# A change to a kernel

A Trainium2 kernel in raw Bass. Each change is traced through the code before it is run; then its result is given, and at the end why.

## The inputs

From the reference program:

~~~python
kernel_name = 'mk_flamingo_gated_d2_seqx_r8_9332f6'
~~~

The reference program's inputs, by name, type and shape:

~~~text
x: float32 [16, 128, 128]
ctx_512: float32 [16, 77, 64]
g_xattn: float32 [2]
g_ffn: float32 [2]
L0_xattn_Wq: float32 [128, 128]
L0_xattn_Wkv: float32 [256, 64]
L0_xattn_Wo: float32 [128, 128]
L0_ffn_gate_w: float32 [128, 8]
L0_ffn_w1: float32 [8, 128, 512]
L0_ffn_w2: float32 [8, 512, 128]
L1_xattn_Wq: float32 [128, 128]
L1_xattn_bq: float32 [128]
L1_xattn_Wk: float32 [64, 128]
L1_xattn_bk: float32 [128]
L1_xattn_Wv: float32 [64, 128]
L1_xattn_bv: float32 [128]
L1_xattn_Wo: float32 [128, 128]
L1_xattn_bo: float32 [128]
L1_ffn_Wr: float32 [8, 128]
L1_ffn_br: float32 [8]
L1_ffn_W1: float32 [8, 512, 128]
L1_ffn_b1: float32 [8, 512]
L1_ffn_W2: float32 [8, 128, 512]
L1_ffn_b2: float32 [8, 128]
L1_ffn_gamma: float32 [128]
L1_ffn_beta: float32 [128]
~~~

## The kernel

This version passes the check below. Parts that the changes do not touch are left out, as marked.

~~~python
from contextlib import ExitStack
import concourse.bass as bass
from concourse import mybir
F32 = mybir.dt.float32
I32 = mybir.dt.int32
U32 = mybir.dt.uint32
BF16 = mybir.dt.bfloat16
ALU = mybir.AluOpType
ACT = mybir.ActivationFunctionType
AX = mybir.AxisListType
P = 128
B = 16
D = 128
# ... lines 14 to 17 left out
HD = D // H
# ... lines 19 to 22 left out
SCALE = HD ** -0.5
# ... lines 24 to 26 left out
ROW = D + 1 + 8
NT = 39
UN = 4
G = 4
NC = 3
KC = 27
KS = 25
SL = 32
M = G * SL
# ... lines 36 to 41 left out
class Step:
    def __init__(self, c, i=None):
        self.c, self.i = c, i
    def back(self, n):
        return Step(self.c - n, self.i)
    def at(self, mult, add=0):
        v = self.c * mult + add
        return v if self.i is None else self.i * (UN * mult) + v
    def lap(self, n, mult, add=0):
        v = (self.c // n) * mult + add
        return v if self.i is None else self.i * (UN // n * mult) + v
    def slot(self, n):
        return self.c % n
class Stage:
    def __init__(self, sem, n, every=1, base=0):
        self.sem, self.n, self.every, self.base = sem, n, every, base
    def wait(self, eng, b, k=None):
        v = b.lap(self.every, self.n, self.base + (self.n if k is None else k))
        if not isinstance(v, int) or v > self.base:
            eng.wait_ge(self.sem, v)
class Ring:
# ... lines 63 to 67 left out
    def wait(self, eng, b):
        r = b.slot(UN)
        v = b.lap(UN, self.per, self.per + self.done[r])
        if not isinstance(v, int) or v > self.done[r]:
            eng.wait_ge(self.sems[r], v)
def pipeline(eng, n, lead, deep, step):
    for s in range(n + deep):
        step(Step(s))
def build(nc, a, out):
    ctx = ExitStack()
    with ctx:
        def sb(name, shape, dt=F32):
            return ctx.enter_context(nc.sbuf_tensor(name, shape, dt))
        def sem(name):
            return ctx.enter_context(nc.semaphore(name))
        x = sb("x", [P, B * D])
        xfa = sb("xfa", [P, B, ROW])
# ... lines 85 to 106 left out
        xn = [sb(f"xn{r}", [P, D]) for r in range(2)]
        xnT = sb("xnT", [P, T])
        stats = [sb(f"stats{r}", [P, 6]) for r in range(2)]
        mv = sb("mv", [P, UN, 2])
        rstd = sb("rstd", [P, 4, 2])
        mx = [sb(f"mx{r}", [P, H]) for r in range(2)]
# ... lines 113 to 119 stand in the diff
        oh = sb("oh", [P, 4, E])
        mb = sb("mb", [P, 2, E], BF16)
        cum = sb("cum", [P, E], BF16)
        gap = sb("gap", [P, B])
        gexp = sb("gexp", [P, B])
        gden = sb("gden", [P, B])
        w01 = sb("w01", [P, B * 2])
        w01g = sb("w01g", [P, B * 2])
        rk = sb("rk", [P, 2, E])
# ... lines 129 to 155 left out
        ob = [sb(f"ob{r}", [P, 2, D]) for r in range(UN)]
# ... lines 157 to 163 left out
        ident = sb("ident", [P, P])
# ... lines 165 to 167 left out
        less = sb("less", [P, G, SL], BF16)
        keep = sb("keep", [M, NC, G * HD])
        keep_v = sb("keep_v", [M, NC, G, G * HD])
        of_head = sb("of_head", [P, 7 * G])
        rows = sb("rows", [P, G, G])
        mask = sb("mask", [P, G])
        wide = sb("wide", [P, 512], BF16)
# ... lines 175 to 186 left out
        zero_row = sb("zero_row", [P, ROW])
        g_in = sb("g_in", [P, 4])
        tg = sb("tg", [P, 4])
# ... lines 190 to 210 left out
        banks = ctx.enter_context(nc.psum_tensor("banks", [P, 8 * 512], F32))
        bank = [banks[:, 512 * i:512 * (i + 1)] for i in range(8)]
        xg_dram = nc.dram_tensor("xg_rows", [E * REGION, ROW], F32, kind="Internal").ap()
        o_dram = [nc.dram_tensor(f"o_rows{l}", [NPAIR + NT * P, D], F32, kind="Internal").ap() for l in range(2)]
        ld = {k: sem("ld_" + k) for k in
              ("x0", "x1", "x2", "x3", "ctx", "w0", "g0", "w1", "wa1", "wa2", "wb1", "wb2", "bias")}
# ... lines 217 to 223 stand in the diff
        def tell(eng, name):
            eng.sem_inc(told[name], 1)
        def hear(eng, name):
            eng.wait_ge(told[name], 1)
        def say(ins, name):
            ins.then_inc(told[name], 1)
        counts = {e: 0 for e in own}
        def linker(eng, name):
            def link(ins):
                counts[name] += 1
                ins.then_inc(own[name], 1)
                eng.wait_ge(own[name], counts[name])
            return link
# ... lines 237 to 249 stand in the diff
        l_nrm, l_gam, l_res = sem("l_nrm"), sem("l_gam"), sem("l_res")
        l_store, l_bet = sem("l_store"), sem("l_bet")
        def rings(name, per, n):
            sems = [sem(f"{name}{r}") for r in range(UN)]
            return [Ring(sems, per, l * n) for l in range(2)]
        s_xg = rings("s_xg", 16, NT)
        s_os = rings("s_os", 16, NT)
        s_ob = rings("s_ob", 32, B)[0]
# ... lines 258 to 263 left out
        def seq(b):
            return slice(b.c * D, (b.c + 1) * D)
        def live(b):
            return 0 <= b.c < B
        def steps(step, more=lambda s: None):
            for s in range(B + 2):
                step(Step(s))
# ... lines 271 to 280 left out
        def live_pair(b):
            return b.c % 2 == 1 and live(b)
        def chosen(s):
            if s.c >= B:
                return THIRD if s.c == B else None
            return s.back(6) if live_pair(s.back(6)) else None
        def placed(s):
            if s.c > B:
                return THIRD
            return s.back(7) if live_pair(s.back(7)) else None
        LAST, PRIOR, THIRD, FOURTH = Step(B - 1), Step(B - 3), Step(B - 5), Step(B - 7)
        LOGITS, COUNT = 2 * T, 2 * T + 2 * E
# ... lines 293 to 312 left out
        def _(sp):
# ... lines 314 to 336 left out
            def attention():
                S = layers[1]
                for c in range(B):
                    s = Step(c)
                    S["cmb"].wait(sp, s.back(UN))
                    for k in range(2):
                        sp.dma_start(ob[s.slot(UN)][:, k, :], o_dram[0][k * NTOK + c * T:k * NTOK + (c + 1) * T, :])\
                            .then_inc(s_ob[s.slot(UN)], 16)
            def load_tiles(l):
# ... lines 346 to 351 left out
                def tile(t):
# ... lines 353 to 358 left out
                    sp.dma_start(xg[t.slot(UN)][:, :], xg_dram[bass.ds(r, P), :]).then_inc(s_xg[l][t.slot(UN)], 16)
# ... lines 360 to 362 left out
            for e in range(E):
                sp.dma_start(xg_dram[e * REGION:e * REGION + P, :], zero_row[:, :]).then_inc(s_zero, 16)
# ... lines 365 to 369 left out
            layers[1]["ex"].wait(sp, Step(B - 1))
# ... lines 371 to 388 left out
        def _(pool):
            link = linker(pool, "pool")
            def fill(out_, pattern, base, mult, keep=ALU.not_equal, value=1.0):
                link(pool.affine_select(out=out_, in_=out_, compare_op=keep, fill=value, base=base,
                                        pattern=pattern, channel_multiplier=mult))
            def iota(out_, pattern, base, mult):
                pool.iota(out_, pattern=pattern, base=base, channel_multiplier=mult,
                          allow_small_or_imprecise_dtypes=True).then_inc(own["pool"], 1)
                counts["pool"] += 1
            link(pool.memset(wide[:, :], 1.0))
            tell(pool, "wide")
            link(pool.memset(ident[:, :], 0.0))
            fill(ident[:, :], [[-1, P]], 0, 1)
            tell(pool, "ident")
            link(pool.memset(rows[:, :, :], 1.0))
            fill(rows[:, :, :], [[-HD, G], [-32, G]], 0, 1, ALU.is_ge, 0.0)
            fill(rows[:, :, :], [[HD, G], [32, G]], HD - 1, -1, ALU.is_ge, 0.0)
            link(pool.memset(zero_row[:, :], 0.0))
            tell(pool, "rows")
            link(pool.memset(keep[:, :, :], 1.0))
            for lo, hi, first in ((0, 1, 0), (1, NC, KC - KS)):
                part_ = keep[:, lo:hi, :].rearrange("p c (j d) -> p c j d", j=G)
                fill(part_, [[0, hi - lo], [-SL, G], [0, HD]], -first, 1, ALU.is_ge, 0.0)
                fill(part_, [[0, hi - lo], [SL, G], [0, HD]], KC - 1, -1, ALU.is_ge, 0.0)
            link(pool.tensor_copy(keep_v[:, :, :, :], keep[:, :, :].unsqueeze(2).to_broadcast([M, NC, G, G * HD])))
            link(pool.memset(kz[:, :, :, :].rearrange("p b c (j k) -> p (b c j) k", j=G)[:, :, KC:SL], 0.0))
            tell(pool, "keep")
            link(pool.memset(mhalf[:, :], -0.5))
            link(pool.tensor_copy(identb[:, :], ident[:, :]))
            pair = ident[:, :].rearrange("p (g a j) -> p g a j", g=G, a=8)
# ... lines 419 to 421 left out
            link(pool.tensor_tensor(four, pair[:, :, 0, :], pair[:, :, 1, :], ALU.add))
            link(pool.tensor_tensor(two, four[:, 0:2, :], four[:, 2:4, :], ALU.add))
            link(pool.tensor_tensor(one, two[:, 0, :], two[:, 1, :], ALU.add))
            link(pool.memset(less[:, :, :], 0.0))
            link(pool.tensor_scalar(less[:, :, 0:KC], one.unsqueeze(2).to_broadcast([P, G, KC]), -1.0, None, ALU.mult))
            for r in range(2):
                link(pool.memset(mxp[r][:, :], 0.0))
            tell(pool, "less")
            def constants():
# ... lines 431 to 447 left out
                link(pool.tensor_copy(xfa[:, :, D], tok[:, :]))
                tell(pool, "consts")
            def rsqrt(stage_, b, out_, tmp, var, exp_):
                apart(pool)
                pool.tensor_scalar(tmp, var, EPS, None, ALU.add).then_inc(stage_.sem, 1)
                stage_.wait(pool, b, 1)
                pool.tensor_tensor(out_, tmp, exp_, ALU.pow).then_inc(stage_.sem, 1)
            def attention(l):
                S = layers[l]
                def scatter(b, j, ks=(0, 1)):
                    at = b.c - 1 + j
                    for k in ks:
                        pool.indirect_dma_start(
                            out=xg_dram, in_=xfa[:, at, :], in_offset=None,
                            out_offset=bass.IndirectOffsetOnAxis(ap=slots[:, at, k:k + 1], axis=0),
                        ).then_inc(s_sc[b.c // 2 % 2], 16)
                def counted(b):
                    cu = S["cu"]
                    S["rk"].wait(pool, b)
                    pool.tensor_tensor(cum[:, :], cum[:, :], mb[:, 0, :], ALU.add).then_inc(cu.sem, 1)
                    cu.wait(pool, b, 1)
                    pool.tensor_tensor(cum[:, :], cum[:, :], mb[:, 1, :], ALU.add).then_inc(cu.sem, 1)
                def placed_rows(b):
                    S["f4"].wait(pool, b)
                    S["f2"].wait(pool, b)
# ... lines 473 to 492 stand in the diff
                        two = mv[:, s.slot(UN):s.slot(UN) + 2, :]
                        S["ln1"].wait(pool, of)
                        S["xn"].wait(pool, s.back(1))
                        rsqrt(rs, of, r_, eps_, two[:, :, 1], mhalf[:, 0:2])
                        rs.wait(pool, of, 2)
                        pool.tensor_tensor(q_, two[:, :, 0], r_, ALU.mult).then_inc(rs.sem, 1)
                        rs.wait(pool, of, 3)
                        pool.tensor_scalar(nq, q_, -1.0, None, ALU.mult).then_inc(rs.sem, 1)
                    if placed(s):
                        counted(placed(s))
                    for b, js in ((b8, (0,)), (b9, (1,))):
                        if live_pair(b) and s.c < B:
# ... lines 505 to 522 left out
            def scatter_tiles(l):
                S = layers[l]
                def tile(t):
# ... lines 526 to 528 left out
                    pool.indirect_dma_start(
                        out=o_dram[l], in_=o_sb[t.slot(UN)][:, :], in_offset=None,
                        out_offset=bass.IndirectOffsetOnAxis(ap=ids[t.slot(UN)][:, :], axis=0),
                    ).then_inc(s_os[l][t.slot(UN)], 16)
# ... lines 533 to 543 left out
            def finish(b):
                pool.wait_ge(l_nrm, b + 1)
                pool.tensor_tensor(nrm[:, b, :], nrm[:, b, :], gam[:, :], ALU.mult).then_inc(l_gam, 1)
                if b not in L_ADDS:
                    pool.wait_ge(l_gam, b + 1)
                    pool.tensor_tensor(res[:, b, :], nrm[:, b, :], x[:, b * D:(b + 1) * D], ALU.add).then_inc(l_res, 1)
            pool.wait_ge(l_bet, 1)
            for n, (lo, hi) in enumerate(L_GROUPS):
                eps_, r_ = (lrs[:, k, lo:hi] for k in range(2))
                pool.wait_ge(l_mv, hi)
                pool.tensor_scalar(eps_, lmv[:, lo:hi, 1], EPS, None, ALU.add).then_inc(l_rs, 1)
# ... lines 555 to 561 left out
        def _(pe):
# ... lines 563 to 565 left out
            def tr(out_, in_, n, idn=ident):
                return pe.transpose(out_, in_, idn[0:n, 0:n])
            def unread(o, n):
                for _ in range(n):
                    mm(o, wide[:, 0:P], wide[:, 0:o.shape[1]])
# ... lines 571 to 573 left out
            def vals(l, b, o):
                cols = wv[l][:, :].rearrange("p (g j d) -> p g j d", g=G, j=G)
                for c in range(NC):
                    rows32 = ctxT[:, b * KL + c * KS:b * KL + c * KS + SL]
                    for j in range(G):
                        ins = mm(o[SL * j:SL * (j + 1), c * G * HD:(c + 1) * G * HD], rows32, cols[:, :, j, :])
# ... lines 580 to 582 left out
            def both_hear(*names):
                for n in names:
                    hear(pe, n)
            def set_up():
                hear(pe, "wide")
                unread(bank[1][:, :], 10)
                hear(pe, "ident")
# ... lines 590 to 625 left out
            def attention(l):
# ... lines 627 to 634 left out
                def upper_scores(b):
# ... lines 636 to 639 left out
                    if l == 1 and b.c == 0:
                        hear(pe, "gate1S")
# ... lines 642 to 648 left out
                def scores(b):
                    S["mx"].wait(pe, b)
                    S["qe"].wait(pe, Step(min(b.c + 1, B - 1)))
                    for c in range(NC):
                        for g in range(G):
                            rows32 = slice(32 * g, 32 * g + 32)
                            mm(score_bank(g)[0:M, c * T:(c + 1) * T], kz[rows32, b.c, c, :],
                               q_s[b.slot(2)][rows32, :], c == 0, False)
                def turn_max(b):
                    S["mp"].wait(pe, b)
                    if l == 0 and b.c == 0:
                        hear(pe, "less")
                    tr(bank[3][:, W:W + T // 2].bitcast(BF16), mxp[b.slot(2)][:, :], P, identb)\
                        .then_inc(S["mt"].sem, 1)
                def less_max(b):
                    S["mtc"].wait(pe, b)
                    for g in (2, 3, 0, 1):
                        rows32 = slice(32 * g, 32 * g + 32)
                        mm(score_bank(g)[0:M, 0:NC * T], less[rows32, :, :],
# ... lines 668 to 675 left out
                def values(b, o):
                    for c in range(NC):
                        for g in range(G):
                            ins = mm(o[32 * g:32 * g + 32, 0:T], v_s[:, b.c, c, 32 * g:32 * g + 32],
                                     probs[b.slot(2)][g][:, c * T:(c + 1) * T], c == 0, c == NC - 1)
                    ins.then_inc(S["pv"].sem, 1)
                def more_values(s):
                    if late_batch(s.c) is not None:
                        if late_batch(s.c) == VE:
                            hear(pe, "kzd0_2")
                        pe.wait_ge(v_kept, late_batch(s.c))
                        if chosen(s):
                            S["f3"].wait(pe, chosen(s), 1)
                        if placed(s):
                            S["f4"].wait(pe, placed(s), 1)
                        vals(0, late_batch(s.c), bank[7][:, 288:])
                def weights(b):
                    for c in range(NC):
                        for g in range(G):
                            ins = mm(bank[6][32 * g:32 * g + 32, T:2 * T], keep[:, c, :],
                                     probs[b.slot(2)][g][:, c * T:(c + 1) * T], c == 0, c == NC - 1)
                    ins.then_inc(S["pv"].sem, 1)
                def logits(b, o):
                    if b.c == 1:
                        pe.wait_ge(ld["g0"], 16 * 3)
                    S["c2"].wait(pe, b)
                    S["f3"].wait(pe, b.back(2), 1)
                    for j in range(2):
                        ins = mm(o[:, LOGITS + E * j:LOGITS + E * (j + 1)], xfT[:, j * P:(j + 1) * P], gate[l][:, :])
                    ins.then_inc(S["lg"].sem, 1)
# ... lines 706 to 711 left out
                def turn_rows(b, o):
                    S["f2"].wait(pe, b)
                    for j in range(2):
                        ins = tr(o[:, j * P:(j + 1) * P], xfa[:, b.c - 1 + j, 0:D], P)
                    ins.then_inc(S["t2"].sem, 1)
                def ranks(b, s):
                    S["f3"].wait(pe, b, 7)
                    S["cu"].wait(pe, b.back(2))
                    S["f4"].wait(pe, b.back(2), 1)
                    if live_pair(s.back(5)):
                        S["c2"].wait(pe, s.back(5))
                    if l == 0 and b.c == 1:
                        hear(pe, "consts")
# ... lines 725 to 729 left out
                    mm(r1, onesb[:, :], cum[:, :], False, True).then_inc(S["rk"].sem, 1)
                def step(s):
                    b1, b2, b3, b4, b5 = (s.back(n) for n in (1, 2, 3, 4, 5))
                    if live(b2):
                        if b2.c == 0:
                            upper_scores(b2)
                        lower_scores(b2)
# ... lines 737 to 747 stand in the diff
                        logits(THIRD, bank[7])
                    if live(b2):
                        turn_max(b2)
                        scores(b2)
                        less_max(b2)
                    if live(s):
                        S["xn"].wait(pe, s)
                        tr(bank[4][:, NC * T:NC * T + P], xn[s.slot(2)][:, :], P).then_inc(S["t1"].sem, 1)
                    if live(b3):
                        project(b3)
                    if live_pair(b5) and s.c < B:
                        if placed(s):
                            S["f4"].wait(pe, placed(s), 1)
# ... lines 761 to 765 left out
                    if live_pair(b4):
                        if l == 0:
                            pe.wait_ge(v_kept, min(s.c + 1, B))
                        if chosen(s):
                            S["f3"].wait(pe, chosen(s), 1)
                        if placed(s):
                            S["f4"].wait(pe, placed(s), 1)
                        turn_rows(b4, bank[7])
                    if live(b1) and b1.c > 0:
                        upper_scores(b1)
                def tail():
                    weighted(LAST)
                    weights(LAST)
# ... lines 779 to 781 left out
                    if l == 0:
                        pe.wait_ge(ld["w1"], 16 * len(LATE))
                        tr(bank[1][:, 0:E], wr_nat[:, :], E)
                        say(tr(bank[1][:, E:E + FC * E], b1_in[:, :], FC * E), "gate1")
# ... lines 786 to 792 left out
                    ranks(PRIOR, Step(B - 1))
# ... lines 794 to 801 left out
                    ranks(LAST, Step(B - 1))
# ... lines 803 to 805 left out
                    if l == 0:
                        S["f4"].wait(pe, LAST, 1)
# ... lines 808 to 815 left out
            def experts(l):
                S = layers[l]
                e_reg = [pe.alloc_register(f"expert{l}_{k}") for k in range(UN)]
                def load_expert(t):
                    apart(pe)
                    pe.reg_load(e_reg[t.slot(UN)], r_exp[0:1, bass.ds(t.at(1), 1)])
                def expert_of(t):
                    return pe.snap(e_reg[t.slot(UN)], min_val=0, max_val=(E - 1) * F)
                def step(s):
                    t1, t2 = s.back(1), s.back(2)
                    if tile_live(s):
                        s_xg[l].wait(pe, s)
                        S["xtc"].wait(pe, s.back(1))
                        tr(bank[0][:, 0:P], xg[s.slot(UN)][:, 0:D], P).then_inc(S["xt"].sem, 1)
                        load_expert(s)
                    if tile_live(t1):
                        S["xtc"].wait(pe, t1)
                        S["act"].wait(pe, t1.back(2))
                        bk = bank[1 + t1.slot(2)]
                        S["wc"].wait(pe, t1)
                        for c in range(FC):
                            ins = mm(bk[:, c * P:(c + 1) * P], w1s[t1.slot(2)][:, c * P:(c + 1) * P],
                                     xgT[t1.slot(2)][:, :])
                        ins.then_inc(S["m1"].sem, 1)
                    if tile_live(t2):
                        S["oc"].wait(pe, t2.back(2))
                        if l == 0 and t2.c == 0:
                            pe.wait_ge(v_kept, B + 4)
                        bk, e2 = bank[5 + t2.slot(2)], expert_of(t2)
                        for c in range(FC):
                            S["act"].wait(pe, t2, c + 1)
                            ins = mm(bk[:, 0:D], hidT[t2.slot(2)][:, c * P:(c + 1) * P],
# ... lines 848 to 851 left out
            for l in range(2):
# ... lines 853 to 857 left out
                hear(pe, f"tiles{l}")
                if l == 0:
                    for g in range(3):
                        hear(pe, f"kza1_{g}")
# ... lines 862 to 864 left out
                if l == 0:
                    for b in range(8):
                        vals(1, b, bank[3 + b // 4][:, b % 4 * NC * G * HD:])
                    S["oc"].wait(pe, Step(NT - 1))
                    unread(bank[0][:, :], 30)
        @block.scalar
        def _(act):
# ... lines 872 to 874 left out
            def masked(l, g, js, src, half=""):
                hear(act, f"k{l}_{g}{half}")
                r = k_rows(g)
                for j in js:
                    dst, n = k_of(r, j)
                    link(act.activation(dst, windows(src[:, :], n), ACT.Identity,
                                        scale=mask[:, j:j + 1], bias=zero_row[:, 0:1]))
                tell(act, f"kza{l}_{g}")
            def set_up():
                for g in range(3):
                    hear(act, f"ctxT{g}")
# ... lines 886 to 888 left out
                say(act.activation(tg[:, :], g_in[:, :], ACT.Tanh), "tg")
                hear(act, "rows")
                hear(act, "mask")
                masked(0, 0, (0, 1), bank[5], "a")
            def more(l):
                def first(s):
                    if s == 0:
                        hear(act, "woT")
                        say(copy(wo[0][:, :], bank[3][:, 0:P]), "woS")
# ... lines 898 to 904 left out
            def attention(l):
                S = layers[l]
                def exps(b, g, n):
                    S["st"].wait(act, b, n)
                    act.activation(probs[b.slot(2)][g][:, :], bank[(4, 5, 0, 1)[g]][0:M, 0:NC * T], ACT.Exp)\
                        .then_inc(S["ex"].sem, 1)
                def normed(s):
                    S["rs1"].wait(act, Step(s.c | 1))
                    S["t1"].wait(act, s.back(2))
                    r = s.slot(2)
                    act.activation(xn[r][:, :], x[:, seq(s)], ACT.Identity, scale=rstd[:, 1, r:r + 1],
                                   bias=rstd[:, 3, r:r + 1]).then_inc(S["xn"].sem, 1)
                def copied(b, o):
                    S["lg"].wait(act, b.back(2))
# ... lines 919 to 924 stand in the diff
                        S["q"].wait(act, b1)
                        S["st"].wait(act, b3)
                        if l == 0:
                            ins = act.activation(q_s[b1.slot(2)][:, :], bank[5][:, NC * T:NC * T + P], ACT.Copy, scale=SCALE)
                        else:
                            ins = act.activation(q_s[b1.slot(2)][:, :], bank[5][:, NC * T:NC * T + P], ACT.Identity,
                                                 scale=SCALE, bias=bqs[:, :])
                        ins.then_inc(S["qe"].sem, 1)
                    if live(s) and s.c != 1:
                        normed(s)
                    if live(b2):
# ... lines 936 to 941 stand in the diff
                        if live(s):
                            S["t1"].wait(act, s)
                        exps(b2, 0, 3)
                        exps(b2, 1, 4)
                    if live(s):
                        S["t1"].wait(act, s)
                        S["q"].wait(act, b1)
                        copy(xnT[:, :], bank[4][:, NC * T:NC * T + P]).then_inc(S["c1"].sem, 1)
                    if live_pair(b4):
                        S["t2"].wait(act, b4)
                        copied(b4, bank[7])
                def tail():
# ... lines 954 to 958 left out
                    S["t2"].wait(act, LAST)
                    copied(LAST, bank[6])
                    if l == 0:
                        masked(1, 1, range(G), bank[4])
                        masked(1, 2, range(G), bank[0])
                        hear(act, "gate1")
                        copy(gate[1][:, :], bank[1][:, 0:E])
                        say(copy(b1_cols[:, :], bank[1][:, E:E + FC * E]), "gate1S")
# ... lines 967 to 969 left out
                    hear(act, f"gap{l}")
                    say(act.activation(gexp[:, :], gap[:, :], ACT.Exp), f"gexp{l}")
                    if l == 0:
                        act.activation(preload[:, 0:1], zero_row[:, 0:1], ACT.Gelu_apprx_tanh)
                return step, tail
            def experts(l):
# ... lines 976 to 978 left out
                def step(s):
                    if tile_live(s):
                        S["xt"].wait(act, s)
                        S["m1"].wait(act, s.back(2))
                        copy(xgT[s.slot(2)][:, :], bank[0][:, 0:P]).then_inc(S["xtc"].sem, 1)
                    t = s.back(1)
                    if tile_live(t):
                        S["m1"].wait(act, t)
                        S["m2"].wait(act, t.back(2))
                        bk, hid = bank[1 + t.slot(2)], hidT[t.slot(2)]
                        if l == 0:
                            act.activation(hid[:, :], bk[:, :], func).then_inc(S["act"].sem, FC)
                        else:
                            act.reg_load(c_reg[t.slot(UN)], r_col[0:1, bass.ds(t.at(1), 1)])
                            e4 = act.snap(c_reg[t.slot(UN)], min_val=0, max_val=(E - 1) * FC)
                            for c in range(FC):
                                act.activation(hid[:, c * P:(c + 1) * P], bk[:, c * P:(c + 1) * P], func,
                                               bias=b1_cols[:, bass.ds(e4 + c, 1)]).then_inc(S["act"].sem, 1)
                return step
            set_up()
# ... lines 999 to 1004 stand in the diff
                if l == 1:
                    hear(act, "cols")
                    hear(act, "gate1S")
                pipeline(act, NT, 8, 1, experts(l))
                if l == 0:
                    act.activation(preload[:, 1:2], zero_row[:, 0:1], ACT.Exp)
            for n, (lo, hi) in enumerate(L_GROUPS):
                act.wait_ge(l_nq, n + 1)
                for b in range(lo, hi):
                    act.activation(nrm[:, b, :], mix[:, b, :], ACT.Identity, scale=lrs[:, 1, b:b + 1],
                                   bias=lrs[:, 3, b:b + 1]).then_inc(l_nrm, 1)
        @block.vector
        def _(_dve):
# ... lines 1018 to 1023 left out
            def masked(g, js, src, half=""):
                hear(dve, f"k0_{g}{half}")
                r = k_rows(g)
                for j in js:
                    dst, n = k_of(r, j)
                    link(dve.tensor_scalar(dst, windows(src[:, :], n), mask[:, j:j + 1], None, ALU.mult))
                tell(dve, f"kzd0_{g}")
            def values_kept(b, src):
                dve.tensor_tensor(v_s[:, b, :, :].rearrange("p c (g j d) -> p (c g) j d", g=G, j=G),
                                  src[:, 0:NC * G * HD].rearrange("p (q d) -> p q d", d=HD).unsqueeze(2)
                                  .to_broadcast([M, NC * G, G, HD]),
                                  keep_v[:, :, :, :].rearrange("p c g (j d) -> p (c g) j d", j=G), ALU.mult)\
                    .then_inc(v_kept, 1)
            def set_up():
# ... lines 1038 to 1041 left out
                tell(dve, "ones")
                hear(dve, "wT")
# ... lines 1044 to 1046 left out
                tell(dve, "w")
                hear(dve, "rows")
                link(dve.tensor_reduce(mask[:, :], rows[:, :, :], AX.X, ALU.max))
                tell(dve, "mask")
            def more(l):
                def first(s):
                    if s == 0:
                        masked(0, (2, 3), bank[0], "d")
                        hear(dve, "keep")
# ... lines 1056 to 1066 left out
            def late():
                link(dve.tensor_copy(bo_3[0:1, :], bo_in[0:1, :]))
                for p in (slice(32, 33), slice(64, 65)):
                    link(dve.tensor_copy(bo_hi[p, 0, :], bo_in[p, :]))
                    link(dve.tensor_tensor(bo_res[p, :], bo_in[p, :], bo_hi[p, 0, :], ALU.subtract))
                    if p.start == 32:
                        link(dve.tensor_copy(bo_3[p, :], bo_res[p, :]))
                    else:
                        link(dve.tensor_copy(bo_hi[p, 1, :], bo_res[p, :]))
                        link(dve.tensor_tensor(bo_3[p, :], bo_res[p, :], bo_hi[p, 1, :], ALU.subtract))
                link(dve.tensor_scalar(bqs[:, :], bq[:, :], SCALE, None, ALU.mult))
                link(dve.tensor_scalar(gam[:, :], gam[:, :], tg[:, 3:4], None, ALU.mult))
                link(dve.tensor_scalar(bet[:, :], bet[:, :], tg[:, 3:4], None, ALU.mult))
                tell(dve, "late")
            def norm_stats(stage_, b, src, st_, mv_, k0):
                apart(dve)
                dve.bn_stats(st_, src).then_inc(stage_.sem, 1)
                stage_.wait(dve, b, k0 + 1)
                apart(dve)
                dve.bn_aggr(mv_, st_).then_inc(stage_.sem, 1)
            def attention(l):
                S = layers[l]
# ... lines 1089 to 1101 stand in the diff
                    S["rs1"].wait(dve, Step((n.c | 1) - UN))
                    norm_stats(S["ln1"], n, x[:, seq(n)], stats[n.slot(2)][:, :], mv[:, n.slot(UN), :], 0)
                def maxima(b):
                    r = b.slot(2)
                    S["mp"].wait(dve, b.back(2))
                    for n, g in enumerate((2, 0)):
                        S["sc"].wait(dve, b, 2 * n + 2)
# ... lines 1109 to 1116 left out
                    if l == 0 and b.c == 0:
                        hear(dve, "less")
                    dve.tensor_copy(hi, m).then_inc(S["mp"].sem, 1)
                    S["mp"].wait(dve, b, 1)
                    dve.tensor_tensor(by_group(mxp[r], G), m, hi, ALU.subtract).then_inc(S["mp"].sem, 1)
                def read_logits(b, o):
                    f3, raw = S["f3"], o[:, LOGITS:LOGITS + 2 * E].rearrange("p (j e) -> p j e", j=2)
                    S["lg"].wait(dve, b)
                    if l == 0:
                        dve.tensor_copy(lg[:, :, :], raw).then_inc(f3.sem, 1)
                    else:
                        dve.tensor_tensor(lg[:, :, :], raw, bc3(br[:, :], 2), ALU.add).then_inc(f3.sem, 1)
                def choose(b):
                    f3, first = S["f3"], b.c - 1
                    taken_ = xfa[:, first:first + 2, D + 1:D + 3].bitcast(U32)
                    if l == 0 and b.c == 1:
                        hear(dve, "consts")
                    f3.wait(dve, b, 1)
                    for j in range(2):
                        dve.max(top[:, first + j, :], lg[:, j, :]).then_inc(f3.sem, 1)
                    f3.wait(dve, b, 3)
                    for j in range(2):
                        dve.max_index(xfa[:, first + j, D + 1:D + 9].bitcast(U32), top[:, first + j, :], lg[:, j, :])\
                            .then_inc(f3.sem, 1)
                    f3.wait(dve, b, 5)
                    S["f4"].wait(dve, b.back(2))
                    ohv = oh[:, :, :].rearrange("p (j k) e -> p j k e", k=2)
                    dve.tensor_tensor(ohv, iota8[:, :].unsqueeze(1).unsqueeze(1).to_broadcast([P, 2, 2, E]),
                                      taken_.unsqueeze(3).to_broadcast([P, 2, 2, E]), ALU.is_equal).then_inc(f3.sem, 1)
                    f3.wait(dve, b, 6)
                    S["cu"].wait(dve, b.back(2))
                    dve.tensor_tensor(mb[:, :, :], ohv[:, :, 0, :], ohv[:, :, 1, :], ALU.add).then_inc(f3.sem, 1)
                def read_ranks(b):
                    S["rk"].wait(dve, b)
                    dve.tensor_tensor(rk[:, :, :], bank[7][:, 272:288].rearrange("p (j e) -> p j e", j=2),
                                      bc3(regoff[:, :], 2), ALU.add).then_inc(S["f4"].sem, 1)
                def place(b):
                    f4, c = S["f4"], b.c
                    f4.wait(dve, b, 1)
                    dve.tensor_tensor(pick[:, :, :].rearrange("p (j k) e -> p k j e", k=2),
                                      oh[:, :, :].rearrange("p (j k) e -> p k j e", k=2),
                                      rk[:, :, :].unsqueeze(1).to_broadcast([P, 2, 2, E]), ALU.mult)\
                        .then_inc(f4.sem, 1)
                    f4.wait(dve, b, 2)
                    with nc.allow_low_precision(reason="row numbers, exact in float32 and int32"):
                        dve.tensor_reduce(slots[:, c - 1:c + 1, :].rearrange("p j k -> p (j k)"), pick[:, :, :],
                                          AX.X, ALU.add).then_inc(f4.sem, 1)
                def divided(b, o):
# ... lines 1165 to 1170 left out
                    dve.tensor_tensor(ons[:, :], o[:, 0:T], den[:, :], ALU.mult).then_inc(rc.sem, 1)
                def residual(b):
                    S["wo"].wait(dve, b)
                    dve.scalar_tensor_tensor(x[:, seq(b)], bank[6][:, 2 * T:3 * T], tg[:, l:l + 1], x[:, seq(b)],
                                             ALU.mult, ALU.add).then_inc(S["x2"].sem, 1)
                def row_stats(b):
# ... lines 1177 to 1182 stand in the diff
                        f1.wait(dve, b, j + 1)
                        dve.bn_aggr(fmv[:, j, :], fstats[:, j, :]).then_inc(f1.sem, 1)
                def step(s):
                    b2, b3 = s.back(2), s.back(3)
                    if s.c == 0:
                        stats_of(s)
                        stats_of(Step(1))
                    if live(b2):
                        maxima(b2)
                    if live(b3):
                        S["pv"].wait(dve, b3)
                        divided(b3, bank[6])
                    if placed(s):
                        if chosen(s):
                            S["lg"].wait(dve, chosen(s))
# ... lines 1198 to 1203 left out
                    if l == 0 and late_batch(s.c - 1) is not None:
                        dve.wait_ge(v_made, late_batch(s.c - 1) + 1)
                        if live_pair(s.back(5)):
                            S["c2"].wait(dve, s.back(5))
                        values_kept(late_batch(s.c - 1), bank[7][:, 288:])
                    if live(Step(s.c + 2)):
                        stats_of(Step(s.c + 2))
                    if live(b3):
                        if l == 0 and b3.c == 0:
                            hear(dve, "tg")
                        residual(b3)
                    if live_pair(b3):
                        row_stats(b3)
# ... lines 1217 to 1223 stand in the diff
                def tail():
                    divided(LAST, bank[5])
                    S["lg"].wait(dve, PRIOR)
                    read_logits(PRIOR, bank[7])
                    residual(LAST)
                    row_stats(LAST)
# ... lines 1230 to 1238 left out
            def route(l):
                tt, ts = dve.tensor_tensor, dve.tensor_scalar
                def total(out_, in_):
                    link(dve.tensor_reduce(out_, in_, AX.X, ALU.add))
                hear(dve, f"count{l}")
# ... lines 1244 to 1246 left out
                link(tt(cmp8[:, :, :], bc3(tE[:, :], E), lt8[:, :, :], ALU.mult))
                total(cE[:, :], cmp8[:, :, :])
                link(dve.scalar_tensor_tensor(dA[:, :], tE[:, :], float(-P), region7[:, :], ALU.mult, ALU.add))
                link(tt(dB[:, :], region7[:, :], nE[:, :], ALU.subtract))
                link(tt(dB[:, 0:E - 1], dB[:, 0:E - 1], nE[:, 1:E], ALU.add))
                link(tt(t8a[:, :, :], inner(iotat[:, :], E), bc3(cE[:, :], NT), ALU.is_ge))
                link(tt(t8b[:, :, :], t8a[:, :, :], bc3(dA[:, :], NT), ALU.mult))
                total(t_up[:, :], t8b[:, :, :])
                link(tt(t8b[:, :, :], t8a[:, :, :], bc3(dB[:, :], NT), ALU.mult))
                total(t_end[:, :], t8b[:, :, :])
                link(tt(t_up[:, :], t_up[:, :], first_row[:, :], ALU.add))
                link(dve.scalar_tensor_tensor(t_row[:, :], t_end[:, :], nE[:, 0:1], t_up[:, :], ALU.add, ALU.min))
                link(dve.tensor_copy(r_row[:, :], t_row[:, :]))
                tell(dve, f"rowsT{l}")
                total(t_e[:, :], t8a[:, :, :])
                link(ts(t_ec[:, :], t_e[:, :], float(E - 1), None, ALU.min))
                link(ts(r_exp[:, :], t_ec[:, :], float(F), None, ALU.mult))
                link(dve.scalar_tensor_tensor(t_valid[:, :], t_row[:, :], iotap[:, :], t_up[:, :], ALU.add, ALU.is_ge))
                link(tt(t_alt[:, :], t_valid[:, :], altbase[:, :], ALU.mult))
                link(tt(t_alt[:, :], altbase[:, :], t_alt[:, :], ALU.subtract))
                tell(dve, f"tiles{l}")
                if l == 1:
                    link(ts(r_col[:, :], t_ec[:, :], float(FC), None, ALU.mult))
                    tell(dve, "cols")
            def gate_gaps(l):
                link(dve.tensor_tensor(gap[:, :], top[:, :, 1], top[:, :, 0], ALU.subtract))
                tell(dve, f"gap{l}")
            def gate_weights(l):
                tt, ts = dve.tensor_tensor, dve.tensor_scalar
                hear(dve, f"gexp{l}")
                wv_ = w01[:, :].rearrange("p (b k) -> p b k", k=2)
                link(ts(gden[:, :], gexp[:, :], 1.0, None, ALU.add))
                link(dve.reciprocal(wv_[:, :, 0], gden[:, :]))
                link(tt(wv_[:, :, 1], wv_[:, :, 0], gexp[:, :], ALU.mult))
            def experts(l):
                S = layers[l]
                w_reg = [dve.alloc_register(f"w_expert{l}_{k}") for k in range(UN)]
                def step(s):
                    if tile_live(s):
                        dve.reg_load(w_reg[s.slot(UN)], r_exp[0:1, bass.ds(s.at(1), 1)])
                        e = dve.snap(w_reg[s.slot(UN)], min_val=0, max_val=(E - 1) * F)
                        S["m1"].wait(dve, s.back(2))
                        apart(dve)
                        dve.tensor_copy(w1s[s.slot(2)][:, :], wa1[:, bass.ds(e, F)]).then_inc(S["wc"].sem, 1)
                    t = s.back(1)
                    if tile_live(t):
                        r, idt = t.slot(UN), S["id"]
# ... lines 1294 to 1297 left out
                        dve.tensor_scalar(idf[:, 0:1], xg[r][:, D + 1:D + 2].bitcast(U32), t_e[:, one], float(NTOK),
                                          ALU.not_equal, ALU.mult).then_inc(idt.sem, 1)
                        idt.wait(dve, t, 1)
                        dve.tensor_tensor(idf[:, 1:2], idf[:, 0:1], xg[r][:, D:D + 1], ALU.add).then_inc(idt.sem, 1)
                        idt.wait(dve, t, 2)
                        dve.tensor_scalar(ids[r][:, :], idf[:, 1:2], t_valid[:, one], t_alt[:, one],
                                          ALU.mult, ALU.add).then_inc(idt.sem, 1)
                    t = s.back(2)
                    if tile_live(t):
# ... lines 1307 to 1309 left out
                        o, src = o_sb[t.slot(UN)][:, :], bank[5 + t.slot(2)][:, 0:D]
                        if l == 0:
                            ins = dve.tensor_copy(o, src)
                        else:
                            e = dve.snap(w_reg[t.slot(UN)], min_val=0, max_val=(E - 1) * F)
                            ins = dve.tensor_tensor(o, src, b2_rows[:, bass.ds(e, D)], ALU.add)
                        ins.then_inc(S["oc"].sem, 1)
                    if l == 0 and 2 <= s.c < 6:
                        kept_from((s.c + 10,), bank[7][:, (s.c - 2) * NC * G * HD:], B + 4 + s.c - 2)
                    if s.c == 6:
                        gate_weights(l)
                    if l == 0 and s.c == 8:
                        dve.wait_ge(ld["w1"], 16 * len(LATE))
# ... lines 1323 to 1328 stand in the diff
                link(dve.memset(cum[:, :], 0.0))
                step, tail = attention(l)
                steps(step, more(l))
                tail()
                S = layers[l]
                S["f4"].wait(dve, LAST)
                route(l)
# ... lines 1336 to 1340 left out
                else:
                    dve.wait_ge(ld["bias"], 16)
# ... lines 1343 to 1347 left out
                else:
                    xv = x[:, :].rearrange("p (b d) -> p b d", b=B)
                    link(dve.tensor_tensor(xv, xv, bet[:, :].unsqueeze(1).to_broadcast([P, B, D]), ALU.add))
                    dve.sem_inc(l_bet, 1)
            def shift(n):
                lo, hi = L_GROUPS[n]
                dve.wait_ge(l_rs, 2 * n + 2)
                dve.scalar_tensor_tensor(lrs[:, 3, lo:hi], lmv[:, lo:hi, 0], -1.0, lrs[:, 1, lo:hi],
                                         ALU.mult, ALU.mult).then_inc(l_nq, 1)
            def add(b):
                dve.wait_ge(l_gam, b + 1)
                dve.tensor_tensor(res[:, b, :], nrm[:, b, :], x[:, b * D:(b + 1) * D], ALU.add).then_inc(l_add, 1)
            for b in range(B + 1):
                if b < B:
                    dve.wait_ge(l_row[[b < hi for lo, hi in L_LOADS].index(True)], 32)
                    dve.scalar_tensor_tensor(mix[:, b, :], obx[:, 0, b, :], w01[:, 2 * b:2 * b + 1],
                                             xfa[:, b, 0:D], ALU.mult, ALU.add).then_inc(l_sum, 1)
# ... lines 1365 to 1367 left out
                if b < B:
                    dve.wait_ge(l_sum, 3 * b + 1)
                    dve.scalar_tensor_tensor(mix[:, b, :], obx[:, 1, b, :], w01[:, 2 * b + 1:2 * b + 2],
                                             mix[:, b, :], ALU.mult, ALU.add).then_inc(l_sum, 1)
# ... lines 1372 to 1376 left out
                for c in L_ADDS:
                    hi = [h for l_, h in L_GROUPS if c < h][0]
                    if b == min(hi + 5 + c % 2, B):
                        add(c)
# ... lines 1381 to 1399 left out
~~~

## The check

Each version is built for the chip and then run in the instruction-level simulator with its race detector on. The run must end, and the outputs must be finite and agree with the reference within bounds. A version can fail by a data race, a semaphore race, a deadlock, NaN or inf, wrong values, a read of memory that it has not written, or a refusal by the build. The simulator fills memory that was never written with NaN and refuses most reads of bytes that still belong to an earlier tile.

## Change 1, to the kernel above

~~~diff
--- before.py
+++ after.py
@@ -113,7 +113,7 @@
         mxp = [sb(f"mxp{r}", [P, P], BF16) for r in range(2)]
         fstats = sb("fstats", [P, 2, 6])
         fmv = sb("fmv", [P, 2, 2])
-        frs = sb("frs", [P, 2, 2])
+        frs = sb("frs", [P, 2, 4])
         xfT = sb("xfT", [P, 2 * T])
         lg = sb("lg", [P, 2, E])
         top = sb("top", [P, B, 8])
@@ -217,7 +217,7 @@
         const = sem("const")
         own = {e: sem("own_" + e) for e in ("pool", "dve", "act", "pe")}
         told = {k: sem("m_" + k) for k in
-                ("wide", "ident", "rows", "keep", "less", "consts", "tg", "wT", "w", "mask", "ones", "woT", "woS", "late", "gate1", "gate1S", "cols",
+                ("wide", "ident", "rows", "keep", "less", "consts", "tg", "wT", "w", "mask", "ones", "woT", "woS", "late", "w01g", "gate1", "gate1S", "cols",
                  "k0_0a", "k0_0d") + tuple(f"{k}{g}" for k in ("ctxT", "ctxS") for g in range(3)) + tuple(
                     f"{k}{l}_{g}" for l in range(2) for k, n in (("k", 3), ("kzd", 3), ("kza", 3))
                     for g in range(n)) + tuple(f"{k}{l}" for l in range(2) for k in ("count", "rowsT", "tiles", "gap", "gexp"))}
@@ -237,13 +237,14 @@
         ONE = dict(cmb=2, ln1=2, xn=1, t1=1, c1=1, q=1, qe=1, sc=4, mx=2, mp=2, mt=1, mtc=1, st=4, ex=4,
                    pv=2, rc=2, wo=1, x2=1,
                    xt=1, xtc=1, id=3, wc=1, m1=1, act=FC, m2=1, oc=1)
-        PAIR = dict(rs1=4, f1=4, rs2=2, f2=2, t2=1, c2=1, lg=1, f3=7, rk=1, f4=3, cu=2)
+        PAIR = dict(rs1=4, f1=4, rs2=4, f2=2, t2=1, c2=1, lg=1, f3=7, rk=1, f4=3, cu=2)
         both = {k: sem(f"s_{k}") for k in ONE | PAIR}
         per_tile = ("xt", "xtc", "id", "wc", "m1", "act", "m2", "oc")
         layers = [
             {k: Stage(both[k], n, 1, l * n * (NT if k in per_tile else 0 if k == "cmb" else B)) for k, n in ONE.items()}
             | {k: Stage(both[k], n, 2, l * n * (B // 2 - (k == "cu"))) for k, n in PAIR.items()}
             for l in range(2)]
+        s_scaled, s_first = sem("s_scaled"), sem("s_first")
         l_row = [sem(f"l_row{g}") for g in range(len(L_LOADS))]
         l_sum, l_mv, l_rs = sem("l_sum"), sem("l_mv"), sem("l_rs")
         l_nq, l_add = sem("l_nq"), sem("l_add")
@@ -473,20 +474,24 @@
                 def deviations(b):
                     S["f1"].wait(pool, b)
                     rsqrt(S["rs2"], b, frs[:, :, 1], frs[:, :, 0], fmv[:, :, 1], mhalf[:, 0:2])
+                    S["rs2"].wait(pool, b, 2)
+                    pool.tensor_tensor(frs[:, :, 2], fmv[:, :, 0], frs[:, :, 1], ALU.mult).then_inc(S["rs2"].sem, 1)
+                    S["rs2"].wait(pool, b, 3)
+                    pool.tensor_scalar(frs[:, :, 3], frs[:, :, 2], -1.0, None, ALU.mult).then_inc(S["rs2"].sem, 1)
                 def step(s):
                     b4, b8, b9 = (s.back(n) for n in (4, 8, 9))
                     if live_pair(b4):
                         deviations(b4)
-                    if live_pair(b4) and b4.c < B - 3:
-                        S["rs2"].wait(pool, b4)
-                        for j in range(2):
-                            pool.tensor_scalar(xfa[:, b4.c - 1 + j, 0:D], x[:, seq(b4.back(1 - j))], fmv[:, j, 0:1],
-                                               frs[:, j, 1:2], ALU.subtract, ALU.mult).then_inc(S["f2"].sem, 1)
                     if s.c == B:
                         placed_rows(FOURTH.back(2))
                         scatter(FOURTH.back(2), 1)
                     if s.c == B + 1:
                         scatter(FOURTH, 1)
+                    if l == 1 and UN <= s.c + 3 < B:
+                        n = Step(s.c + 3)
+                        pool.wait_ge(s_scaled, n.c - UN + 1)
+                        pool.tensor_tensor(x[:, seq(n)], ob[n.slot(UN)][:, 0, :], x[:, seq(n)], ALU.add)\
+                            .then_inc(s_first, 1)
                     if live(s) and s.c % 2 == 0:
                         rs, of = S["rs1"], Step(s.c + 1)
                         eps_, r_, q_, nq = (rstd[:, k, :] for k in range(4))
@@ -737,11 +742,11 @@
                     if live(b3):
                         weighted(b3)
                         values(b3, bank[6])
+                    if live(b3):
+                        weights(b3)
                     if live(b1):
                         S["c1"].wait(pe, b1)
                         mm(bank[5][:, NC * T:NC * T + P], wq[l][:, :], xnT[:, :]).then_inc(S["q"].sem, 1)
-                    if live(b3):
-                        weights(b3)
                     if placed(s):
                         ranks(placed(s), s)
                     if s.c == B:
@@ -919,6 +924,12 @@
                     copy(xfT[:, :], o[:, 0:2 * P]).then_inc(S["c2"].sem, 1)
                 def step(s):
                     b1, b2, b3, b4 = (s.back(n) for n in (1, 2, 3, 4))
+                    if l == 1 and UN <= s.c + 3 < B:
+                        n = Step(s.c + 3)
+                        s_ob.wait(act, n)
+                        rows0 = ob[n.slot(UN)][:, 0, :]
+                        act.activation(rows0, rows0, ACT.Identity, scale=w01g[:, 2 * n.c:2 * n.c + 1],
+                                       bias=zero_row[:, 0:1]).then_inc(s_scaled, 1)
                     if live(s) and s.c == 1:
                         normed(s)
                     if live(b1):
@@ -936,6 +947,11 @@
                         S["mt"].wait(act, b2)
                         S["st"].wait(act, b3)
                         copy(mxs[:, :], bank[3][:, W:W + T // 2].bitcast(BF16)).then_inc(S["mtc"].sem, 1)
+                        if live_pair(b4) and b4.c < B - 3:
+                            S["rs2"].wait(act, b4)
+                            for j in range(2):
+                                act.activation(xfa[:, b4.c - 1 + j, 0:D], x[:, seq(b4.back(1 - j))], ACT.Identity,
+                                               scale=frs[:, j, 1:2], bias=frs[:, j, 3:4]).then_inc(S["f2"].sem, 1)
                         S["pv"].wait(act, b2.back(2))
                         exps(b2, 2, 1)
                         exps(b2, 3, 2)
@@ -999,6 +1015,7 @@
             for l in range(2):
                 if l == 1:
                     hear(act, "late")
+                    hear(act, "w01g")
                 step, tail = attention(l)
                 steps(step, more(l))
                 tail()
@@ -1089,13 +1106,15 @@
                 def stats_of(n):
                     if l == 1:
                         cm = S["cmb"]
-                        s_ob.wait(dve, n)
-                        for k in range(2):
-                            if k:
-                                cm.wait(dve, n, 1)
-                            dve.scalar_tensor_tensor(x[:, seq(n)], ob[n.slot(UN)][:, k, :],
-                                                     w01g[:, 2 * n.c + k:2 * n.c + k + 1], x[:, seq(n)],
-                                                     ALU.mult, ALU.add).then_inc(cm.sem, 1)
+                        if n.c < UN:
+                            s_ob.wait(dve, n)
+                            dve.scalar_tensor_tensor(x[:, seq(n)], ob[n.slot(UN)][:, 0, :], w01g[:, 2 * n.c:2 * n.c + 1],
+                                                     x[:, seq(n)], ALU.mult, ALU.add).then_inc(cm.sem, 1)
+                            cm.wait(dve, n, 1)
+                        else:
+                            dve.wait_ge(s_first, n.c - UN + 1)
+                        dve.scalar_tensor_tensor(x[:, seq(n)], ob[n.slot(UN)][:, 1, :], w01g[:, 2 * n.c + 1:2 * n.c + 2],
+                                                 x[:, seq(n)], ALU.mult, ALU.add).then_inc(cm.sem, 1 if n.c < UN else 2)
                         cm.wait(dve, n, 2)
                     elif n.c % 4 == 0:
                         dve.wait_ge(ld[f"x{n.c // 4}"], 16)
@@ -1177,6 +1196,7 @@
                     f1 = S["f1"]
                     S["x2"].wait(dve, b)
                     S["f2"].wait(dve, b.back(2))
+                    S["rs2"].wait(dve, b.back(2))
                     for j in range(2):
                         dve.bn_stats(fstats[:, j, :], x[:, seq(b.back(1 - j))]).then_inc(f1.sem, 1)
                     for j in range(2):
@@ -1217,7 +1237,7 @@
                     if chosen(s):
                         choose(chosen(s))
                 def normalised(b):
-                    S["rs2"].wait(dve, b)
+                    S["rs2"].wait(dve, b, 2)
                     for j in range(2):
                         dve.tensor_scalar(xfa[:, b.c - 1 + j, 0:D], x[:, seq(b.back(1 - j))], fmv[:, j, 0:1],
                                           frs[:, j, 1:2], ALU.subtract, ALU.mult).then_inc(S["f2"].sem, 1)
@@ -1323,6 +1343,7 @@
                         late()
                     if l == 0 and s.c == 10:
                         link(dve.tensor_scalar(w01g[:, :], w01[:, :], tg[:, 2:3], None, ALU.mult))
+                        tell(dve, "w01g")
                 return step
             set_up()
             for l in range(2):
~~~

### Trace

1. The diff, in order.
   - `frs` grows to [P, 2, 4].
   - `told` gains "w01g".
   - `rs2` goes from 2 to 4 per pair.
   - New semaphores `s_scaled` and `s_first`.
   - Pool `deviations` adds two instructions (frs columns 2 and 3). The Pool write of `xfa` goes. Pool adds `ob[...][:, 0, :]` into `x` in layer 1.
   - PE issues `weights(b3)` before the q matmul (banks 6 and 5).
   - Act scales `ob` in place and writes `xfa`, incrementing `f2`. It also hears "w01g".
   - DVE `stats_of` splits at `n.c < UN`. `row_stats` adds an `rs2` wait, and `normalised` waits for `rs2` at 2. DVE tells "w01g".

2. `rs2` values. `rsqrt` increments twice, then comes `S["rs2"].wait(pool, b, 2)`, an increment, a wait for 3, and an increment. For layer 0, b=1: lap = 0, so values run 1..4. For b=3 they are 5..8, and for b=15 29..32. The layer 1 base is 4·8 = 32, which matches eight pairs. The `deviations(LAST)` call is among left-out lines, but any call makes four increments. `normalised` needs only `frs[:, j, 1:2]` and `fmv`, and the second increment carries that column. Closed.

3. Can Pool overwrite `frs` while Act reads it for the previous pair? `deviations(b)` waits for `f1(b)`. The first `bn_stats` of `row_stats(b)` stands behind `S["f2"].wait(dve, b.back(2))`, and `f2` is incremented by the two Act reads. For b=3: f2(1) is at 2, then f1(3), then Pool writes. The columns 2 and 3 follow later in the same chain. No overlap.

4. Can DVE overwrite `fmv` while Pool's third instruction reads `fmv[:, :, 0]`? The old `f2` wait covered this when Pool did the normalising. Now `S["rs2"].wait(dve, b.back(2))` asks for all four: for b=3 the value 4. At b=1, back(2) is -1, lap gives base+0, and the wait is skipped. In layer 0 nothing came before.
   In layer 1 the last reader is layer 0's LAST. Pool's fourth instruction is held by the wait for 3, so the read has ended before any later Pool work. The layer 0 ranks (`cu`, `rk`, `f4`) and `S["f4"].wait(dve, LAST)` carry this to DVE if `deviations(LAST)` precedes `counted(PRIOR)`. In any case Pool's layer 1 `rs1` increments come behind that wait for 3, and DVE waits for `rs1` in `stats_of` before layer 1's first `row_stats`. Ordered.

5. Act's `xfa` block. It sits inside `if live(b2)`. The pairs 1, 3, ..., 11 fall on s = 5..15, where b2 = 3..13 is live, so all six occur. Pairs 13 and 15 stay with DVE's `normalised`. The arithmetic is x·rstd + (−mean·rstd), with scale and bias as [P, 1] fp32 operands, which ACTIVATE takes (the Trainium skill, "ScalarE: Activation LUTs"). Only rounding differs.
   Act's x read follows `x2` through f1 and rs2. `placed_rows` already has `S["f2"].wait(pool, b)`, so the scatter DMA sees Act's bytes. `turn_rows` also waits for `f2`. DVE writes only columns D+1 and up, disjoint from 0:D.

6. Does Act's `rs2` wait close a cycle? At Act step t it needs Pool step t's first item, which needs f1(t−4) from DVE step t−1. That `row_stats` needs f2(t−6), from Act step t−2. Pool's earlier step t−1 needs `s_scaled` from the start of Act step t−1 and `rk` from PE step t−1. Every edge points backward or to an earlier place in the step, so no cycle appears in the printed lines.

7. Layer 1 combine. The guard `UN <= s.c + 3 < B` gives s = 1..12 and n = 4..15 on both Act and Pool.
   - n=4: Act waits for ring slot 0 at two loads of its second lap, scales, and `s_scaled`=1. Pool waits for 1, adds, and `s_first`=1. DVE at step 2 waits for 1.
   - n=9: all are 6.
   - n=15: all are 12.
   DVE's `ob[:, 1, :]` read has no `s_ob` wait of its own for n≥4, but the chain s_ob, s_scaled, s_first covers both loads, since 32 increments count both k.

8. `cmb`: n<4 gives 1 and 1; n≥4 gives one increment of 2. After n=4 the value is 10, and `cm.wait(dve, n, 2)` asks 4·2+2 = 10. SP's load for c=8 waits for cmb(4)=10, which follows Act's write, Pool's read and DVE's read of the slot. An engine increment above one already occurs with `then_inc(S["act"].sem, FC)`. Refilling is safe.

9. Is `x[:, seq(n)]` still in use when Pool writes it? Layer 0's readers on Act precede the scaling in Act's in-order queue. DVE's residual and normalising ended before the layer 0 ranks. Layer 1 readers of that sequence follow `s_first`. At the same step other engines touch other sequences.

10. Deadlock over the combine: DVE step t waits for Pool step t−1, whose add waits for the head of Act step t−1. Act's load wait for n=t+2 depends on cmb(t−2), from DVE step t−4. All earlier.

11. `w01g` on Act: DVE's `link` waits for the write, then `tell(dve, "w01g")` at s.c == 10 of layer 0 experts; Act hears before layer 1. DVE does not wait on Act's layer 1 there. `zero_row` was written before `tell(pool, "rows")`, which Act heard in set-up.

12. PE swap. `values(b3)` and `weights(b3)` keep their order, so the clears in bank 6 and the `pv` count keep their meaning. Does `weights` lose protection from the `c1` wait? It reads the same `probs` as `values`, and `values` already writes bank 6 just before, so a reader still on that bank would already meet `values`. `keep` is covered by tell "keep", DVE's `values_kept`, and `v_kept`. The q matmul still follows `c1(b1)`, which Act issues after its bank 5 exps of that step. Clean.

13. Space grows by 16 bytes per partition, and three semaphores are added; the Trainium skill, "Trainium Architecture — The Big Picture", gives 256, and the names visible sum to roughly 140.

14. No fault was found. The riskiest new access is Act reading `frs` while Pool prepares the next pair, closed by `S["f2"].wait(dve, b.back(2))` ahead of `f1`; beside it, Pool's late `fmv` read is closed by the added `rs2` wait. Left-out tail lines and rounding near routing ties keep some doubt. The forecast is a pass.

Verdict before the run: it passes the check (chance of passing: 84 in 100).

### Result

The version passed the check.

## Why change 1 passed

A near version failed with a semaphore race:

~~~text
SemaphoreRace: Pool (I-1738) increments semaphore 172:s_cmb from 8 to 9 and is not ordered after DVE (I-12819)'s wait for it >= 5, which can be met by DVE (I-12817) (incremented it to 5) and also by this update: on hardware the wait may pass after either.
~~~

From that version to this one:

~~~diff
--- before.py
+++ after.py
@@ -245,5 +245,5 @@
             | {k: Stage(both[k], n, 2, l * n * (B // 2 - (k == "cu"))) for k, n in PAIR.items()}
             for l in range(2)]
-        s_scaled = sem("s_scaled")
+        s_scaled, s_first = sem("s_scaled"), sem("s_first")
         l_row = [sem(f"l_row{g}") for g in range(len(L_LOADS))]
         l_sum, l_mv, l_rs = sem("l_sum"), sem("l_mv"), sem("l_rs")
@@ -492,5 +492,5 @@
                         pool.wait_ge(s_scaled, n.c - UN + 1)
                         pool.tensor_tensor(x[:, seq(n)], ob[n.slot(UN)][:, 0, :], x[:, seq(n)], ALU.add)\
-                            .then_inc(S["cmb"].sem, 1)
+                            .then_inc(s_first, 1)
                     if live(s) and s.c % 2 == 0:
                         rs, of = S["rs1"], Step(s.c + 1)
@@ -1111,7 +1111,9 @@
                             dve.scalar_tensor_tensor(x[:, seq(n)], ob[n.slot(UN)][:, 0, :], w01g[:, 2 * n.c:2 * n.c + 1],
                                                      x[:, seq(n)], ALU.mult, ALU.add).then_inc(cm.sem, 1)
-                        cm.wait(dve, n, 1)
+                            cm.wait(dve, n, 1)
+                        else:
+                            dve.wait_ge(s_first, n.c - UN + 1)
                         dve.scalar_tensor_tensor(x[:, seq(n)], ob[n.slot(UN)][:, 1, :], w01g[:, 2 * n.c + 1:2 * n.c + 2],
-                                                 x[:, seq(n)], ALU.mult, ALU.add).then_inc(cm.sem, 1)
+                                                 x[:, seq(n)], ALU.mult, ALU.add).then_inc(cm.sem, 1 if n.c < UN else 2)
                         cm.wait(dve, n, 2)
                     elif n.c % 4 == 0:
~~~

The easiest place to break is the two-part sum into `x` in layer 1, where Pool now adds row 0 for n of 4 and up while DVE adds row 0 itself for n below 4. In the near version both engines incremented `s_cmb`. DVE's wait for 5 is `cm.wait(dve, n, 1)` at n=2, meant for DVE's own first add. Pool's increment from 8 to 9 belongs to n=4. That add stands behind `s_scaled`, then the `s_ob` load, and SP issues that load once cmb reaches 2. Nothing there follows DVE's wait for 5 or DVE's increment to 5, so Pool's count could stand in for DVE's own. The rule behind the message: a wait must not be meetable by an update that is ordered after neither the wait nor the increments it counts. The VectorE page of the Trainium skill says a same-engine read after write needs more than the DRAIN, so a wait met early could let the second add read stale `x`; not run.

The passing code gives Pool `s_first`, which only Pool increments in the printed lines and which DVE awaits with `dve.wait_ge(s_first, n.c - UN + 1)`. `s_cmb` is then incremented by DVE alone. `then_inc(cm.sem, 1 if n.c < UN else 2)` keeps its total at two per sequence, so n=4 still ends at 10 and SP's slot waits keep their meaning.

The trace in hindsight. The forecast was right. Steps 7 and 8 decided it: the `s_first` values 1, 6 and 12, the `cmb` total of 10 after n=4, and the chain from the `ob` loads through `s_scaled` recount correctly. Neither asked which engines increment each semaphore, so the risk shown by the near run closed only implicitly.

Step 5 is false in "DVE writes only columns D+1 and up": `normalised` on DVE writes `xfa[:, b.c - 1 + j, 0:D]`, which the same step assigns to pairs 13 and 15.

Step 2 on `deviations(LAST)`, the end of step 4, and step 12 on bank 6 rested partly on left-out lines. The pass settles the doubts about the tail and about rounding near routing ties for this check, not for the chip.

To carry over. When part of an accumulation moves to another engine, list who increments each semaphore and check that every lower-valued wait, or else the increments it counts, is ordered before the new engine's increment. If it is not, look for a separate semaphore and recount the old one's total.
